# A change to a kernel

A Trainium2 kernel in Tile for eight cores. Each change is traced through the code before it is run; then its result is given, and at the end why.

## The inputs

From the reference program:

~~~python
kernel_name = 'mk_metaformer_d1_conv_nchw256_r4_142b62'
_drawn_inputs = setup_float32
def setup_float32(seed: int=0):
    np.random.seed(seed)
    _w = jnp.asarray
    def _rec_inputs():
        import jax
        import jax.numpy as jnp
        _gk = jax.random.key(0)
        x = -0.0003929 + 0.9999 * jax.random.normal(jax.random.fold_in(_gk, 1), (16, 64, 32, 32), jnp.float32)
        return x
    x = _rec_inputs()
    def _L0_conv_setup():
        import jax, jax.numpy as jnp
        import numpy as np
        from jax import lax
        DN = ('NCHW', 'OHWI', 'NCHW')
        key = jax.random.key(0)
        k1, k2 = jax.random.split(key)
        N, C_IN, H, W, C_OUT, K = (16, 64, 32, 32, 64, 3)
        x = jax.random.normal(k1, (N, C_IN, H, W), dtype=jnp.float32)
        stdv = 1.0 / np.sqrt(C_IN * K * K)
        weight = jax.random.uniform(k2, (C_OUT, K, K, C_IN), dtype=jnp.float32, minval=-stdv, maxval=stdv)
        return {'x': x, 'weight': weight}
    _L0_conv_all = _L0_conv_setup()
    _L0_conv_in = {k: v for k, v in _L0_conv_all.items() if k in ('weight',)}
    del _L0_conv_all
    def _L0_ffn_setup():
        import math
        import jax, jax.numpy as jnp
        import numpy as np
        CAPACITY_FACTOR = 1.25
        TOP_K = 2
        LN_EPS = 1e-05
        def _layer_norm(x, gamma, beta):
            mu = jnp.mean(x, axis=-1, keepdims=True)
            var = jnp.var(x, axis=-1, keepdims=True)
            return (x - mu) * jax.lax.rsqrt(var + LN_EPS) * gamma + beta
        key = jax.random.key(0)
        ks = jax.random.split(key, 4)
        B, S, D, F, E = (8, 1024, 64, 128, 8)
        x = jax.random.normal(ks[0], (B, S, D), dtype=jnp.float32)
        Wr = jax.random.normal(ks[1], (D, E), dtype=jnp.float32) / np.sqrt(D)
        br = jnp.zeros((E,), jnp.float32)
        W1 = jax.random.normal(ks[2], (E, D, F), dtype=jnp.float32) / np.sqrt(D)
        b1 = jnp.zeros((E, F), jnp.float32)
        W2 = jax.random.normal(ks[3], (E, F, D), dtype=jnp.float32) / np.sqrt(F)
        b2 = jnp.zeros((E, D), jnp.float32)
        gamma = jnp.ones((D,), jnp.float32)
        beta = jnp.zeros((D,), jnp.float32)
        return {'x': x, 'Wr': Wr, 'br': br, 'W1': W1, 'b1': b1, 'W2': W2, 'b2': b2, 'gamma': gamma, 'beta': beta}
    _L0_ffn_all = _L0_ffn_setup()
    _L0_ffn_in = {k: v for k, v in _L0_ffn_all.items() if k in ('Wr', 'br', 'W1', 'b1', 'W2', 'b2', 'gamma', 'beta')}
    del _L0_ffn_all
    return {'x': x, 'L0_conv_weight': _L0_conv_in['weight'], 'L0_ffn_Wr': _L0_ffn_in['Wr'], 'L0_ffn_br': _L0_ffn_in['br'], 'L0_ffn_W1': _L0_ffn_in['W1'], 'L0_ffn_b1': _L0_ffn_in['b1'], 'L0_ffn_W2': _L0_ffn_in['W2'], 'L0_ffn_b2': _L0_ffn_in['b2'], 'L0_ffn_gamma': _L0_ffn_in['gamma'], 'L0_ffn_beta': _L0_ffn_in['beta']}
def setup_float32(seed=0):
    import zlib
    import numpy as np
    out = dict(_drawn_inputs(seed))
    spreads = {'L0_ffn_br': (0.0, 0.1),
     'L0_ffn_b1': (0.0, 0.8),
     'L0_ffn_b2': (0.0, 0.8),
     'L0_ffn_gamma': (1.0, 0.6),
     'L0_ffn_beta': (0.0, 0.8)}
    factors = {'L0_ffn_Wr': 8.0}
    for name, (base, spread) in spreads.items():
        noise = np.random.default_rng([zlib.crc32(name.encode()), seed]).standard_normal(out[name].shape)
        drawn = base * np.exp(spread * noise) if base else spread * noise
        out[name] = jnp.asarray(drawn.astype(out[name].dtype))
    for name, factor in factors.items():
        out[name] = (out[name] * factor).astype(out[name].dtype)
    return out
def setup_inputs():
    return {k: jnp.asarray(v).astype(jnp.bfloat16) for k, v in setup_float32(0).items()}
~~~

## The kernel

This version passes the check below.

~~~python
import concourse.bass as bass
import concourse.tile as tile
from concourse import mybir
from concourse.libnrt import PhysicalAddress, get_dma_mask_from_physical, logical_to_physical_core_id
F32 = mybir.dt.float32
BF = mybir.dt.bfloat16
I32 = mybir.dt.int32
U32 = mybir.dt.uint32
ACT = mybir.ActivationFunctionType
ALU = mybir.AluOpType
AX = mybir.AxisListType
ET = mybir.EngineType
GROUPS = [list(range(8))]
WARM = (19, 2, 3, 1)
FILL = 2
EPS_HI = 1.0013580322265625e-05
EPS_LO = 1e-5 - EPS_HI
PIECES = [(0, 0, 256), (0, 256, 256), (1, 0, 256), (1, 256, 256)]
def input_shard_spec():
    return {"x": (("core_a", "core_b", "hbm"), None, None, None)}
def kernel(tc, ins, outs):
    nc = tc.nc
    out = outs[0]
    V, S, P, G = nc.vector, nc.scalar, nc.tensor, nc.gpsimd
    x_d = ins["x"][:, :, :, :].rearrange("n c h w -> (n c) (h w)")
    with tc.sbuf_pool(name="sb", bufs=1) as sb, tc.psum_pool(name="ps", bufs=1) as ps, tc.manual_schedule():
        uid = [0]
        def T(shape, dt, name):
            return sb.tile(shape, dt, name=name, tag=name)
        def PB(shape, dt, bank):
            uid[0] += 1
            return ps.tile(shape, dt, name=f"ps{uid[0]}", tag=f"ps{uid[0]}", offset=2048 * bank)
        half = lambda h: slice(64 * h, 64 * h + 64)
        xs = T([128, 1024], BF, "xs")
        wraw = T([64, 9, 64], BF, "wraw")
        w1z = [T([128, 8, 128], BF, f"w1z{h}") for h in range(2)]
        wr = T([128, 16], BF, "wr")
        gam = T([128, 2], BF, "gam")
        w2 = T([128, 8, 64], BF, "w2")
        b1r = T([8, 128], BF, "b1r")
        b2r = T([8, 64], BF, "b2r")
        br1 = T([1, 8], BF, "br1")
        rwall = T([16, 8], F32, "rwall")
        NP = len(PIECES)
        every = [T([128, 8, n], BF, f"every{k}") for k, (_, _, n) in enumerate(PIECES)]
        mine = [e[:, 0, :] for e in every]
        X0 = 17 * 32
        nc.scalar.dma_start(out=wraw[:], in_=ins["L0_conv_weight"][:, :, :, :].rearrange("o a b i -> o (a b) i"))
        nc.sync.dma_start(out=xs[:, 0:X0], in_=x_d[:, 0:X0])
        nc.sync.dma_start(out=xs[:, X0:1024], in_=x_d[:, X0:1024])
        S.preload_act_table_set("natural_log_exp_and_others")
        warm = T([128, 512], BF, "warm")
        V.memset(warm[:], 0.0)
        V.memset(wr[:], 0.0)
        for h in range(2):
            nc.sync.dma_start(out=wr[half(h), 8 * h:8 * h + 8], in_=ins["L0_ffn_Wr"][:, :])
        nc.sync.dma_start(out=br1[:], in_=ins["L0_ffn_br"][:].unsqueeze(0))
        nc.sync.dma_start(out=w2[:], in_=ins["L0_ffn_W2"][:, :, :].rearrange("e f d -> f e d"))
        nc.sync.dma_start(out=b2r[:], in_=ins["L0_ffn_b2"][:, :])
        nc.sync.dma_start(out=b1r[:], in_=ins["L0_ffn_b1"][:, :])
        for h in range(2):
            nc.sync.dma_start(out=w1z[h][half(h)], in_=ins["L0_ffn_W1"][:, :, :].rearrange("e d f -> d e f"))
        for h in range(2):
            nc.sync.dma_start(out=gam[half(h), 0:1], in_=ins["L0_ffn_gamma"][:].unsqueeze(1))
            nc.sync.dma_start(out=gam[half(h), 1:2], in_=ins["L0_ffn_beta"][:].unsqueeze(1))
        with tc.collective(replica_groups=GROUPS, shared_outs=[rwall[:], *[e[:] for e in every]], sems=1 + 2 * NP) as cc:
            ident = T([128, 128], BF, "ident")
            G.memset(ident[:], 0.0)
            G.affine_select(out=ident[:], in_=ident[:], compare_op=ALU.not_equal, fill=1.0, base=0,
                            pattern=[[-1, 128]], channel_multiplier=1)
            cneg = T([128, 128], BF, "cneg")
            V.memset(cneg[:], 0.0)
            for h in range(2):
                V.memset(cneg[half(h), half(h)], -1.0 / 64)
            bones = T([128, 2], BF, "bones")
            V.memset(bones[:], 0.0)
            for h in range(2):
                V.memset(bones[half(h), h:h + 1], 1.0 / 64)
            onesb = T([1, 512], BF, "onesb")
            V.memset(onesb[:], 1.0)
            eps = T([2, 16], BF, "eps")
            V.memset(eps[:], EPS_LO)
            V.memset(eps[0:1], EPS_HI)
            ones2 = T([2, 128], BF, "ones2")
            V.memset(ones2[:], 1.0)
            capf = T([16, 128], F32, "capf")
            V.memset(capf[:], 1024.0 / 2560.0)
            cm = T([128, 128], BF, "cm")
            V.tensor_tensor(cm[:], cneg[:], ident[:], ALU.add)
            ci = T([64, 2, 2, 64], BF, "ci")
            for k in range(2):
                V.tensor_scalar(ci[:, k, 0], cm[:64, :64], 0.5 - k, None, ALU.mult)
                V.tensor_scalar(ci[:, k, 1], ident[:64, :64], 0.5 - k, None, ALU.mult)
            xb = T([128, 34, 34], BF, "xb")
            xp = T([128, 34, 32], BF, "xp")
            G.memset(xb[:, 0, :], 0.0)
            G.memset(xb[:, 33, :], 0.0)
            G.memset(xb[:, 1:33, 0:1], 0.0)
            G.memset(xb[:, 1:33, 33:34], 0.0)
            G.memset(xp[:, 0, :], 0.0)
            G.memset(xp[:, 33, :], 0.0)
            rr2 = T([128, 2, 18], BF, "rr2")
            G.memset(rr2[:], 0.0)
            id38 = T([128, 128], BF, "id38")
            G.tensor_scalar(id38[:], ident[:], 0.375, None, ALU.mult)
            G.tensor_scalar(wr[:], wr[:], 1.0 / 1024, None, ALU.mult)
            mask = T([2, 2, 8], F32, "mask")
            G.memset(mask[:], 0.5)
            G.affine_select(out=mask[:], in_=mask[:], compare_op=ALU.is_equal, fill=0.0, base=0,
                            pattern=[[-1, 2], [0, 8]], channel_multiplier=1)
            ones2f = T([2, 128], F32, "ones2f")
            G.memset(ones2f[:], 1.0)
            for h in range(2):
                G.memset(w1z[h][half(1 - h)], 0.0)
            b2d = T([8, 2, 64], BF, "b2d")
            for h in range(2):
                G.tensor_copy(b2d[:, h, :], b2r[:])
            w2a = T([128, 8, 32], F32, "w2a")
            G.tensor_tensor(w2a[:], w2[:, :, 0:32], w2[:, :, 32:64], ALU.add)
            n = 16
            while n:
                G.tensor_tensor(w2a[:, :, 0:n], w2a[:, :, 0:n], w2a[:, :, n:2 * n], ALU.add)
                n //= 2
            w2m = T([128, 8], F32, "w2m")
            G.tensor_scalar(w2m[:], w2a[:, :, 0], 1.0 / 64, None, ALU.mult)
            w2c = T([128, 8, 64], BF, "w2c")
            G.tensor_tensor(w2c[:], w2[:], w2m[:].unsqueeze(2).broadcast_to([128, 8, 64]), ALU.subtract)
            gb2 = T([128, 2], F32, "gb2")
            G.tensor_copy(gb2[:], gam[:])
            gamf, betf = gb2[:, 0:1], gb2[:, 1:2]
            wm_ps = PB([128, 512], F32, 7)
            def busy(n, dst, cols=128):
                for _ in range(n):
                    P.matmul(dst[:, 0:cols], warm[:, 0:128], warm[:, 0:cols], start=True, stop=True)
            busy(WARM[0], wm_ps)
            sg = T([64, 12, 64], BF, "sg")
            gp = T([64, 9, 64], BF, "gp")
            sgv = sg[:, 0:9].rearrange("o (a b) i -> o a b i", a=3)
            p1 = T([128, 32, 32], BF, "p1")
            c_ps = [PB([128, 16, 32], F32, 4 + k) for k in range(2)]
            cv = [c[:].rearrange("p a b -> p (a b)") for c in c_ps]
            P.matmul(cv[0], cm[:], xs[:, 0:512], start=True, stop=True)
            P.matmul(cv[1][:, 0:32], cm[:], xs[:, 512:X0], start=True, stop=True)
            busy(WARM[1], wm_ps)
            P.matmul(cv[1][:, 32:512], cm[:], xs[:, X0:1024], start=True, stop=True)
            busy(WARM[2], wm_ps)
            S.activation(sg[:, 0:3], wraw[:, 0:3], ACT.Sign)
            V.tensor_scalar(gp[:, 3:9], wraw[:, 3:9], 0.0, None, ALU.is_gt)
            V.scalar_tensor_tensor(sg[:, 3:9], wraw[:, 3:9], 0.0, gp[:, 3:9], ALU.is_lt, ALU.subtract)
            S.activation(xb[:, 1:17, 1:33], c_ps[0][:], ACT.Sign)
            S.activation(xb[:, 17:18, 1:33], c_ps[1][:, 0:1, :], ACT.Sign)
            V.tensor_tensor(sg[:, 9:12], sgv[:, :, 0], sgv[:, :, 1], ALU.mult)
            V.tensor_tensor(sg[:, 9:12], sg[:, 9:12], sgv[:, :, 2], ALU.mult)
            wtc_ps = [PB([128, 4, 64], F32, b) for b in range(3)]
            wtc = T([128, 12, 64], BF, "wtc")
            wtr = T([128, 12, 64], BF, "wtr")
            def wtrans(dst, which, t):
                for f in range(2):
                    P.matmul(dst[half(f)], sg[:, t], ci[:, 1 if 3 <= t <= 9 else 0, which], start=True, stop=True)
            for t in range(12):
                wtrans(wtc_ps[t // 4][:, t % 4], 0, t)
            for b in range(3):
                S.activation(wtc[:, 4 * b:4 * b + 4], wtc_ps[b][:], ACT.Copy)
            S.activation(xb[:, 18:33, 1:33], c_ps[1][:, 1:16, :], ACT.Sign)
            for a, b in ((0, 17), (17, 32)):
                V.tensor_tensor(p1[:, a:b, :], xb[:, a + 1:b + 1, 0:32], xb[:, a + 1:b + 1, 2:34], ALU.mult)
                V.tensor_tensor(xp[:, a + 1:b + 1, :], p1[:, a:b, :], xb[:, a + 1:b + 1, 1:33], ALU.mult)
            def conv(dst, w, center, q, taps):
                for t in taps:
                    for h in range(2):
                        for f in range(2):
                            r0 = 16 * q + 8 * f
                            if t == 0:
                                lhsT = center[half(h), half(h)]
                                rhs = xs[half(h), r0 * 32:r0 * 32 + 256].rearrange("p (a b) -> p a b", b=32)
                            elif t < 10:
                                kh, kw = divmod(t - 1, 3)
                                lhsT = w[half(h), t - 1, :]
                                rhs = xb[half(h), r0 + kh:r0 + kh + 8, kw:kw + 32]
                            else:
                                lhsT = w[half(h), t - 1, :]
                                rhs = xp[half(h), r0 + t - 10:r0 + t - 2, :]
                            P.matmul(dst[h][half(f)], lhsT, rhs, start=(t == 0), stop=(t == 12), skip_group_check=True)
            c2_ps = [[PB([128, 8, 32], F32, (6 if q == 0 else 4) + h) for h in range(2)] for q in range(2)]
            sm = PB([128, 512], F32, 3)
            v2_ps = [sm[:, 8 * q:8 * q + 8] for q in range(2)]
            g_ps = [PB([128, 64], F32, 6)[:]]
            lgt = PB([128, 24], F32, 7)
            rwb_ps = lgt[:, 0:16]
            ld_ps = lgt[:, 16:24]
            bw_ps = PB([128, 512], F32, 2)
            b_ps = bw_ps[:, 0:24]
            c2b = T([128, 2, 512], BF, "c2b")
            sq2 = T([128, 2, 512], BF, "sq2")
            lv = T([128, 2, 8], F32, "lv")
            gb = T([128, 2, 8, 8], BF, "gb")
            xt = T([128, 2, 512], BF, "xt")
            def add_eps(dst):
                P.matmul(dst, ones2[:], eps[:, 0:dst.shape[1]], start=True, stop=False, skip_group_check=True)
            def variance(dst, blocks):
                for j, b in enumerate(blocks):
                    P.matmul(dst[:, 2 * j:2 * j + 2], b, bones[:], start=False, stop=True, skip_group_check=True)
            def evac(q):
                src = [c2_ps[q][i][:].rearrange("p a b -> p (a b)") for i in range(2)]
                cs = slice(q * 256, q * 256 + 256)
                S.activation(sq2[:, 0, cs], src[0], ACT.Square)
                V.tensor_copy(c2b[:, 1, cs], src[1])
                S.activation(c2b[:, 0, cs], src[0], ACT.Copy)
                V.tensor_tensor(sq2[:, 1, cs], c2b[:, 1, cs], c2b[:, 1, cs], ALU.mult)
            def blocks(q):
                return [(h, q * 256 + b * 128) for h in range(2) for b in range(2)]
            def var2(q):
                variance(v2_ps[q], [sq2[:, h, c:c + 128] for h, c in blocks(q)])
            def rstd2(q):
                S.activation(rr2[:, q].rearrange("p (h c) -> p h c", h=2)[:, :, 0:8:2], lv[:, q].rearrange("p (h c) -> p h c", h=2), ACT.Exp, scale=-0.5)
            def router(q):
                for j, (h, c) in enumerate(blocks(q)):
                    P.matmul(g_ps[q][:, 16 * j:16 * j + 16], c2b[:, h, c:c + 128], wr[:], start=True, stop=True, skip_group_check=True)
                V.tensor_copy(gb[:, q].rearrange("p a b -> p (a b)"), g_ps[q])
            def logits(q):
                if q == 0:
                    P.matmul(lg_ps, onesb[:, 0:2], br1[:], start=True, stop=False, skip_group_check=True)
                for j in range(8):
                    h, b = divmod(j, 4)
                    c = 8 * h + 2 * b
                    P.matmul(lg_ps, rr2[:, q, c:c + 2], gb[:, q, j, :], start=False, stop=(q == 1 and j == 7), skip_group_check=True)
            b1T = T([128, 8], F32, "b1T")
            b2T = T([128, 8], BF, "b2T")
            b2c = T([128, 8], F32, "b2c")
            conv(c2_ps[0], wtc, cm, 0, range(13))
            evac(0)
            add_eps(sm[:, 0:16])
            conv(c2_ps[1], wtc, cm, 1, range(13))
            var2(0)
            evac(1)
            S.activation(lv[:, 0], v2_ps[0], ACT.Ln)
            rstd2(0)
            router(0)
            lg_ps = PB([2, 8], F32, 4)[:]
            g_ps.append(PB([128, 64], F32, 5)[:])
            wtr_ps = [PB([128, n, 64], F32, b) for n, b in ((8, 0), (4, 1))]
            for t in range(12):
                wtrans(wtr_ps[0][:, t] if t < 8 else wtr_ps[1][:, t - 8], 1, t)
            router(1)
            var2(1)
            S.activation(lv[:, 1], v2_ps[1], ACT.Ln)
            rstd2(1)
            logits(0)
            V.tensor_copy(wtr[:, 0:8], wtr_ps[0][:])
            S.activation(wtr[:, 8:12], wtr_ps[1][:], ACT.Copy)
            P.matmul(b_ps[:, 0:8], b1r[:], ident[:8, :8], start=True, stop=True, skip_group_check=True)
            P.matmul(b_ps[:, 8:16], b2d[:].rearrange("e h d -> e (h d)"), ident[:8, :8], start=True, stop=True, skip_group_check=True)
            S.activation(b1T[:], b_ps[:, 0:8], ACT.Copy)
            S.activation(b2T[:], b_ps[:, 8:16], ACT.Copy)
            logits(1)
            x2_ps = [PB([128, 2, 8, 32], F32, h) for h in range(2)]
            x2v = [[x2_ps[h][:, q] for h in range(2)] for q in range(2)]
            m2 = T([2, 1], F32, "m2")
            e2 = T([2, 8], F32, "e2")
            s2 = T([2, 1], F32, "s2")
            q2 = T([2, 1], F32, "q2")
            rw2 = T([2, 8], F32, "rw2")
            V.tensor_reduce(m2[:], lg_ps, AX.X, ALU.max, negate=True)
            S.activation(e2[:], lg_ps, ACT.Exp, bias=m2[:], accum_out=s2[:])
            V.reciprocal(q2[:], s2[:])
            V.tensor_scalar(rw2[:], e2[:], q2[:], None, ALU.mult)
            inc = cc.remote_dma_broadcast_einops(rwall[:], rw2[:], remote_sem=cc.sems[0], repeat="R p f -> S (R p) f")
            rwd = T([2, 2, 8], F32, "rwd")
            V.tensor_tensor(rwd[:], mask[:], rw2[:].unsqueeze(1).broadcast_to([2, 2, 8]), ALU.mult)
            def bcast(dst, cols, idn):
                for i, c in enumerate(cols):
                    b, f = divmod(i, 2)
                    P.matmul(dst[half(f), b * 128:(b + 1) * 128], c.broadcast_to([128, 64]), idn[:], start=True, stop=True)
            conv(x2v[0], wtr, ident, 0, range(2))
            P.matmul(b_ps[:, 16:24], cm[:], b2T[:], start=True, stop=True, skip_group_check=True)
            S.activation(b2c[:], b_ps[:, 16:24], ACT.Copy)
            conv(x2v[0], wtr, ident, 0, range(2, 7))
            rb_ps = [PB([128, 512], F32, b) for b in (4, 5)]
            for h in range(2):
                bcast(rb_ps[h][:], [rr2[:, q, 9 * h + 2 * b:9 * h + 2 * b + 1] for q in range(2) for b in range(4)], ident)
                V.tensor_tensor(xt[:, h], c2b[:, h], rb_ps[h][:], ALU.mult)
            conv(x2v[0], wtr, ident, 0, range(7, 8))
            S.preload_act_table(ACT.Gelu)
            cc.wait_inc(cc.sems[0], inc, acquire=[rwall[:]])
            P.matmul(rwb_ps, ones2f[:], rwd[:].rearrange("p a b -> p (a b)"), start=True, stop=True, skip_group_check=True)
            P.matmul(ld_ps, capf[:], rwall[:], start=True, stop=True, skip_group_check=True)
            conv(x2v[0], wtr, ident, 0, range(8, 13))
            conv(x2v[1], wtr, ident, 1, range(4))
            rc = T([128, 8], F32, "rc")
            V.reciprocal(rc[:], ld_ps)
            z = T([128, 2, 8], F32, "z")
            V.scalar_tensor_tensor(z[:], rc[:].unsqueeze(1).broadcast_to([128, 2, 8]), 1.0, rwb_ps.rearrange("p (a b) -> p a b", a=2), ALU.min, ALU.mult)
            m8 = T([128, 2, 8], F32, "m8")
            ix = T([128, 2, 8], U32, "ix")
            regs = {}
            for h in range(2):
                V.max(m8[:, h], z[:, h])
            V.max_index(ix[:, 0], m8[:, 0], z[:, 0])
            V.max_index(ix[:, 1], m8[:, 1], z[:, 1])
            t8 = T([128, 2, 8], F32, "t8")
            for h in range(2):
                S.activation(t8[:, h], m8[:, h], ACT.Tanh, bias=m8[:, h, 0:1], scale=-1.0)
            def load_regs(h, engine):
                _, vals = nc.values_load_multi_w_load_instructions(
                    ix[0:1, h, 0:2], engines={engine}, min_val=0, max_val=7,
                    skip_runtime_bounds_check_because="max_index over 8 values gives 0..7")
                regs[engine, h] = vals
            load_regs(0, ET.DVE)
            load_regs(1, ET.Pool)
            nt = T([128, 2, 8], F32, "nt")
            rn = T([128, 2, 8], F32, "rn")
            e8 = T([128, 2, 8], F32, "e8")
            s8 = T([128, 2], F32, "s8")
            q8 = T([128, 2], F32, "q8")
            dp = T([128, 2], F32, "dp")
            th = T([128, 2], F32, "th")
            tw = T([128, 2, 2], F32, "tw")
            w2s = T([128, 2, 2, 64], BF, "w2s")
            b2s = T([128, 2], F32, "b2s")
            b2t = T([128, 2], F32, "b2t")
            b2u = T([128, 2], F32, "b2u")
            hb = [[T([128, 2, n], BF, f"hb{k}_{s}") for s in range(2)] for k, (_, _, n) in enumerate(PIECES)]
            sq3 = [T([128, n], BF, f"sqc{k}") for k, (_, _, n) in enumerate(PIECES)]
            u = [T([128, n], BF, f"u{k}") for k, (_, _, n) in enumerate(PIECES)]
            ny = T([128, NP, 8], F32, "ny")
            na = T([128, NP, 8], F32, "na")
            nw = T([128, NP, 8], F32, "nw")
            r3 = T([128, NP, 8], BF, "r3")
            yb = [PB([128, 512], F32, b) for b in (2, 3, 7, 2)]
            y_ps = [b[:, 0:256] for b in yb]
            rb = yb[:2]
            r = []
            h_ps = {}
            def mm1(k, s):
                h, c0, n = PIECES[k]
                h_ps[k, s] = PB([128, 2, 256], F32, (4, 5, 6)[(2 * k + s) % 3])
                for f in range(2):
                    P.matmul(h_ps[k, s][:, f, 0:n], w1z[f][:, bass.ds(regs[ET.PE, h][s], 1), :].rearrange("p a f -> p (a f)"),
                             xt[:, h, c0:c0 + n], start=True, stop=True)
            def gelu(k, s):
                h, c0, n = PIECES[k]
                S.activation(hb[k][s][:], h_ps[k, s][:, :, 0:n], ACT.Gelu, bias=b1T[:, bass.ds(regs[ET.Activation, h][s], 1)])
            def mm2i(k):
                h, c0, n = PIECES[k]
                P.matmul(y_ps[k], ident[:], xt[:, h, c0:c0 + n], start=True, stop=False, skip_group_check=True)
            def mm2(k, s):
                h, c0, n = PIECES[k]
                for f in range(2):
                    P.matmul(y_ps[k][half(f), :], w2s[:, h, s, :], hb[k][s][:, f, :], start=False, stop=(s == 1), skip_group_check=True)
            def bank3(k):
                if k == 2:
                    rb.append(PB([128, 512], F32, 6))
                elif k == 3:
                    rb.append(PB([128, 512], F32, 4))
                r.append(rstd(k))
            def eps3(k):
                add_eps(rb[k][:, 256:260])
            def square(k):
                h, c0, n = PIECES[k]
                S.activation(sq3[k][:], y_ps[k], ACT.Square, bias=b2s[:, h:h + 1])
            def var3(k):
                variance(rb[k][:, 256:264], [sq3[k][:, b:b + 128] for b in range(0, PIECES[k][2], 128)])
            def rstd(k):
                w = 2 * (PIECES[k][2] // 128)
                v, y, a, ww = rb[k][:, 256:256 + w], ny[:, k, 0:w], na[:, k, 0:w], nw[:, k, 0:w]
                steps = [
                    lambda: V.tensor_scalar(y.bitcast(I32), v.bitcast(I32), -0.5, float(0x5F3759DF), ALU.mult, ALU.add),
                    lambda: V.tensor_tensor(a, y, y, ALU.mult),
                    lambda: V.tensor_tensor(ww, a, v, ALU.mult),
                    lambda: V.scalar_tensor_tensor(a, ww, -10.0 / 3, ww, ALU.add, ALU.mult),
                    lambda: V.scalar_tensor_tensor(r3[:, k, 0:w], a, 5.0, y, ALU.add, ALU.mult),
                ]
                def run(n):
                    for _ in range(n):
                        steps.pop(0)()
                return run
            def bc3(k):
                bcast(rb[k][:, 256:512], [r3[:, k, j:j + 1] for j in range(4)], id38)
            def evac3(k, E):
                h, c0, n = PIECES[k]
                if E is S:
                    S.activation(u[k][:], y_ps[k], ACT.Identity, bias=b2g[:, h:h + 1], scale=gamf)
                    return
                V.scalar_tensor_tensor(u[k][:], y_ps[k], b2s[:, h:h + 1], gamf.broadcast_to([128, n]), ALU.add, ALU.mult)
            def scale3(k):
                V.tensor_tensor(u[k][:], u[k][:], rb[k][:, 256:512], ALU.mult)
            def add3(k):
                h, c0, n = PIECES[k]
                x2 = x2_ps[h][:].rearrange("p q a b -> p (q a b)")[:, c0:c0 + n]
                V.scalar_tensor_tensor(mine[k], u[k][:], betf, x2, ALU.add, ALU.add)
            b2g = T([128, 2], F32, "b2g")
            def weights(h):
                E, et = (V, ET.DVE) if h == 0 else (G, ET.Pool)
                for i in range(2):
                    E.tensor_scalar(w2s[:, h, i, :], w2c[:, bass.ds(regs[et, h][i], 1), :].rearrange("p a d -> p (a d)"),
                                    tw[:, h, i:i + 1], None, ALU.mult)
                for i, dst in enumerate((b2t, b2u)):
                    E.tensor_tensor(dst[:, h:h + 1], b2c[:, bass.ds(regs[et, h][i], 1)], tw[:, h, i:i + 1], ALU.mult)
                E.tensor_tensor(b2s[:, h:h + 1], b2t[:, h:h + 1], b2u[:, h:h + 1], ALU.add)
                E.tensor_tensor(b2g[:, h:h + 1], b2s[:, h:h + 1], gamf, ALU.mult)
            for h in range(2):
                V.tensor_scalar(nt[:, h], t8[:, h], 1.0, None, ALU.add)
            for h in range(2):
                V.reciprocal(rn[:, h], nt[:, h])
            for h in range(2):
                V.tensor_tensor_reduce(e8[:, h], rn[:, h], rn[:, h], 1.0, -8.0, ALU.add, ALU.add, s8[:, h:h + 1])
            for h in range(2):
                V.reciprocal(q8[:, h:h + 1], s8[:, h:h + 1])
            for h in range(2):
                V.scalar_tensor_tensor(dp[:, h:h + 1], rn[:, h, 1:2], -1.0, q8[:, h:h + 1], ALU.add, ALU.mult)
            def top2(h):
                S.activation(th[:, h:h + 1], dp[:, h:h + 1], ACT.Tanh)
            def top2w(h):
                for i in range(2):
                    V.tensor_scalar(tw[:, h, i:i + 1], th[:, h:h + 1], i - 0.5, 0.5, ALU.mult, ALU.add)
            mm2i(1)
            mm2i(2)
            load_regs(0, ET.PE)
            load_regs(0, ET.Activation)
            mm1(0, 0)
            mm1(0, 1)
            gelu(0, 0)
            mm1(1, 0)
            mm2i(0)
            conv(x2v[1], wtr, ident, 1, range(4, 7))
            top2(0)
            gelu(0, 1)
            top2w(0)
            mm1(1, 1)
            load_regs(1, ET.PE)
            weights(0)
            gelu(1, 0)
            mm1(2, 0)
            mm2(0, 0)
            load_regs(1, ET.Activation)
            gelu(1, 1)
            mm2(0, 1)
            bank3(0)
            eps3(0)
            mm2(1, 0)
            square(0)
            mm2(1, 1)
            top2(1)
            bank3(1)
            eps3(1)
            var3(0)
            square(1)
            top2w(1)
            conv(x2v[1], wtr, ident, 1, range(7, 10))
            r[0](1)
            r[0](1)
            weights(1)
            gelu(2, 0)
            evac3(0, V)
            var3(1)
            mm1(2, 1)
            r[0](1)
            mm1(3, 0)
            r[1](1)
            r[0](1)
            gelu(2, 1)
            r[1](1)
            mm1(3, 1)
            r[0](1)
            r[1](1)
            evac3(1, V)
            bc3(0)
            gelu(3, 0)
            mm2(2, 0)
            r[1](1)
            mm2(2, 1)
            scale3(0)
            conv(x2v[1], wtr, ident, 1, range(10, 13))
            r[1](1)
            square(2)
            add3(0)
            gelu(3, 1)
            bc3(1)
            bank3(2)
            eps3(2)
            bank3(3)
            eps3(3)
            scale3(1)
            var3(2)
            mm2i(3)
            mm2(3, 0)
            r[2](1)
            mm2(3, 1)
            r[2](1)
            add3(1)
            square(3)
            r[2](1)
            evac3(2, S)
            r[2](1)
            var3(3)
            r[2](1)
            r[3](1)
            evac3(3, S)
            bc3(2)
            r[3](1)
            r[3](1)
            scale3(2)
            r[3](1)
            add3(2)
            r[3](1)
            bc3(3)
            scale3(3)
            add3(3)
            od = out[:, :, :, :].rearrange("(r n) c (q f h) w -> n q f c r (h w)", r=8, q=2, f=2)
            for arm in tc.SwitchCoreId([ET.Pool, ET.SP], n=512):
                rank = arm.logical % 8
                root = logical_to_physical_core_id(arm.logical - rank, arm.node_id_4, trn_type="TRN2")
                pa = PhysicalAddress.from_phys(root)
                me = arm.pa.phys
                if rank:
                    for k in range(NP):
                        for f in range(2):
                            cc.remote_dma(every[k][half(f), rank, :], every[k][half(f), 0, :], remote_sem=cc.sems[1 + 2 * k + f],
                                          pid=pa.pnc, routing_id=pa.rid, dma_engine_mask=get_dma_mask_from_physical(me, root))
                else:
                    srcs = [logical_to_physical_core_id(arm.logical + j, arm.node_id_4, trn_type="TRN2") for j in range(1, 8)]
                    inc = sum(bin(get_dma_mask_from_physical(q, me)).count("1") for q in srcs)
                    def store(k, r0, r1, fs):
                        h, c0, n = PIECES[k]
                        for f in fs:
                            nc.sync.dma_start(out=od[h, c0 // 256, f, :, r0:r1, :], in_=every[k][half(f), r0:r1, :])
                    store(0, 0, 1, range(2))
                    for k in range(NP):
                        for f in range(2):
                            cc.wait_inc(cc.sems[1 + 2 * k + f], inc, acquire=[every[k][half(f), 1:8]])
                            store(k, 0 if k else 1, 8, [f])
~~~

## The check

Each version is built for the chip and then run in the instruction-level simulator with its race detector on. The run must end, and the outputs must be finite and agree with the reference within bounds. A version can fail by a data race, a semaphore race, a deadlock, NaN or inf, wrong values, a read of memory that it has not written, or a refusal by the build. The simulator fills memory that was never written with NaN and refuses most reads of bytes that still belong to an earlier tile. Tile gives a tile its slot at its first write; tiles of one tag take their slots in the order in which the code first writes them, while other ready work may be reordered; a deadlock over slots is found when the kernel is built.

## Change 1, to the kernel above

~~~diff
--- before.py
+++ after.py
@@ -328,8 +328,8 @@
             r3 = T([128, NP, 8], BF, "r3")
             yb = [PB([128, 512], F32, b) for b in (2, 3, 7, 2)]
             y_ps = [b[:, 0:256] for b in yb]
-            rb = yb[:2]
-            r = []
+            rb = dict(enumerate(yb[:2]))
+            r = {}
             h_ps = {}
             def mm1(k, s):
                 h, c0, n = PIECES[k]
@@ -349,10 +349,10 @@
                     P.matmul(y_ps[k][half(f), :], w2s[:, h, s, :], hb[k][s][:, f, :], start=False, stop=(s == 1), skip_group_check=True)
             def bank3(k):
                 if k == 2:
-                    rb.append(PB([128, 512], F32, 6))
+                    rb[k] = PB([128, 512], F32, 6)
                 elif k == 3:
-                    rb.append(PB([128, 512], F32, 4))
-                r.append(rstd(k))
+                    rb[k] = PB([128, 512], F32, 4)
+                r[k] = rstd(k)
             def eps3(k):
                 add_eps(rb[k][:, 256:260])
             def square(k):
@@ -415,16 +415,16 @@
                     V.tensor_scalar(tw[:, h, i:i + 1], th[:, h:h + 1], i - 0.5, 0.5, ALU.mult, ALU.add)
             mm2i(1)
             mm2i(2)
+            mm2i(0)
             load_regs(0, ET.PE)
             load_regs(0, ET.Activation)
             mm1(0, 0)
             mm1(0, 1)
             gelu(0, 0)
-            mm1(1, 0)
-            mm2i(0)
             conv(x2v[1], wtr, ident, 1, range(4, 7))
             top2(0)
             gelu(0, 1)
+            mm1(1, 0)
             top2w(0)
             mm1(1, 1)
             load_regs(1, ET.PE)
@@ -435,67 +435,66 @@
             load_regs(1, ET.Activation)
             gelu(1, 1)
             mm2(0, 1)
+            mm1(2, 1)
+            square(0)
+            mm2(1, 0)
+            mm2(1, 1)
+            top2(1)
+            gelu(2, 0)
+            bank3(1)
+            eps3(1)
             bank3(0)
             eps3(0)
-            mm2(1, 0)
-            square(0)
-            mm2(1, 1)
-            top2(1)
-            bank3(1)
-            eps3(1)
+            top2w(1)
             var3(0)
-            square(1)
-            top2w(1)
             conv(x2v[1], wtr, ident, 1, range(7, 10))
             r[0](1)
-            r[0](1)
+            evac3(0, V)
             weights(1)
-            gelu(2, 0)
-            evac3(0, V)
-            var3(1)
-            mm1(2, 1)
-            r[0](1)
-            mm1(3, 0)
-            r[1](1)
+            square(1)
+            mm1(3, 1)
             r[0](1)
             gelu(2, 1)
-            r[1](1)
-            mm1(3, 1)
+            r[0](1)
+            var3(1)
+            mm1(3, 0)
             r[0](1)
             r[1](1)
+            gelu(3, 1)
+            r[0](1)
+            r[1](1)
+            mm2(2, 0)
             evac3(1, V)
             bc3(0)
-            gelu(3, 0)
-            mm2(2, 0)
+            mm2(2, 1)
             r[1](1)
-            mm2(2, 1)
             scale3(0)
             conv(x2v[1], wtr, ident, 1, range(10, 13))
+            square(2)
             r[1](1)
-            square(2)
-            add3(0)
-            gelu(3, 1)
-            bc3(1)
+            gelu(3, 0)
             bank3(2)
             eps3(2)
+            r[1](1)
+            add3(0)
+            var3(2)
+            mm2i(3)
+            bc3(1)
+            r[2](1)
+            evac3(2, S)
+            r[2](1)
+            mm2(3, 0)
+            scale3(1)
+            mm2(3, 1)
             bank3(3)
             eps3(3)
-            scale3(1)
-            var3(2)
-            mm2i(3)
-            mm2(3, 0)
             r[2](1)
-            mm2(3, 1)
-            r[2](1)
+            square(3)
             add3(1)
-            square(3)
-            r[2](1)
-            evac3(2, S)
             r[2](1)
             var3(3)
             r[2](1)
             r[3](1)
-            evac3(3, S)
             bc3(2)
             r[3](1)
             r[3](1)
@@ -503,6 +502,7 @@
             r[3](1)
             add3(2)
             r[3](1)
+            evac3(3, V)
             bc3(3)
             scale3(3)
             add3(3)
@@ -524,8 +524,8 @@
                         h, c0, n = PIECES[k]
                         for f in fs:
                             nc.sync.dma_start(out=od[h, c0 // 256, f, :, r0:r1, :], in_=every[k][half(f), r0:r1, :])
-                    store(0, 0, 1, range(2))
+                    store(0, 0, 1, [0])
                     for k in range(NP):
                         for f in range(2):
                             cc.wait_inc(cc.sems[1 + 2 * k + f], inc, acquire=[every[k][half(f), 1:8]])
-                            store(k, 0 if k else 1, 8, [f])
+                            store(k, 0 if k or f else 1, 8, [f])
~~~

### Trace

1. Hunks in order.
   - `rb` and `r` become dicts, and `bank3` assigns `rb[k]` and `r[k]`. Banks 6 and 4 are kept for k=2 and k=3.
   - `mm2i(0)` (bank 2) moves ahead of `load_regs(0, ET.PE)`. `mm1(1, 0)` (bank 6) moves behind `gelu(0, 1)`.
   - The tail of the manual order is rewritten. `mm1(2, 1)` comes earlier, `mm1(3, 1)` (bank 5) precedes `mm1(3, 0)` (bank 4), `bank3(1)/eps3(1)` precede `bank3(0)/eps3(0)`, and `square(0)` precedes `eps3(0)`. `evac3(3, V)` replaces `evac3(3, S)` and comes later.
   - Stores: the early one covers only f=0 of row 0, and the loop's start row becomes `0 if k or f else 1`.

2. Dicts. `rb` starts as {0: yb[0], 1: yb[1]}. Does any use precede its entry? `eps3(1)` uses rb[1], present from the start. `r[1]` is set by `bank3(1)`, `r[0]` by `bank3(0)`, and both precede the first `r[0](1)`. `bank3(2)` precedes `eps3(2)`, and `bank3(3)` precedes `eps3(3)`. With lists, calling 1 before 0 would have swapped `r`; keyed assignment does not.

3. Banks of `h_ps`, from `(4, 5, 6)[(2 * k + s) % 3]`: 00→4, 01→5, 10→6, 11→4, 20→5, 21→6, 30→4, 31→5. Each new holder is tested against the old holder's reader:
   - 11 on bank 4 follows gelu(0,0).
   - 20 on bank 5 follows gelu(0,1).
   - 21 on bank 6 follows gelu(1,0).
   - 31 on bank 5 follows gelu(2,0).
   - 30 on bank 4 follows gelu(1,1).
   - rb[2] on bank 6 follows gelu(2,1).
   - rb[3] on bank 4 follows gelu(3,0).

   In each case the last reader stands earlier in the code, and the swapped pair 31/30 is on different banks (5 and 4), so the swap changes no holder's predecessor.

4. Bank 2. `bw_ps` is last read by the `b2c` activation, far above, so `mm2i(0)` can take the bank. `yb[3]` takes bank 2 at `mm2i(3)`. Is `yb[0]` finished by then? Its uses are mm2i(0), mm2(0,0), mm2(0,1), eps3(0), square(0), var3(0), evac3(0, V), the r[0] steps, bc3(0), and `scale3(0)` reading `rb[0][:, 256:512]`; all precede `mm2i(3)`. `add3(0)` reads u[0], betf and x2_ps only. The bank is free at that point.

5. The has_written bits. The Trainium skill (PSUM page) states that a first_mm matmul clears the bits of the whole bank over the quadrants written. `add_eps` has `start=True` and writes 128 partitions, so any unfinished y group in that bank would lose its sum.
   - Bank 2: mm2i(0), mm2(0,0), mm2(0,1) all precede eps3(0).
   - Bank 3: mm2i(1), mm2(1,0), mm2(1,1) precede eps3(1).
   - Banks 6 and 4 hold no y group, and y_ps[2] in bank 7 has no other group during its life.
   - For y_ps[3], mm2i(3) comes after `bc3(0)`, the last start in bank 2 for piece 0.

   Could `bc3(k)` clear eps/variance bits too early? It runs after the variance has been read by the five steps. Sums survive.

6. Counts of the five-step closures.
   - r[0]: after conv 7..10, after mm1(3,1), after gelu(2,1), after mm1(3,0), after gelu(3,1). That is 5, then bc3(0).
   - r[1]: two beside the last two r[0] steps, one after mm2(2,1), one after square(2), one after eps3(2). That is 5, then bc3(1). The first of these follows var3(1).
   - r[2]: two around evac3(2,S), one after eps3(3), one after add3(1), one after var3(3). That is 5, then bc3(2).
   - r[3]: one before bc3(2), two after it, one around scale3(2), one after add3(2). That is 5, then bc3(3).

   No list is popped empty, and no r3 column is broadcast before it is written.

7. Operands per piece. gelu(2,0) now precedes weights(1); it needs only `b1T` and `regs[ET.Activation, 1]`, loaded before gelu(1,1). mm1(2,1) needs `regs[ET.PE, 1]`, loaded after mm1(1,1). mm2(2,0) needs w2s half 1 from GpSimd `weights(1)`, which stands earlier and follows top2w(1). evac3(2,S) reads b2g column 1 from the same call. square(2) reads b2s column 1. mm2(3,0) and mm2(3,1) follow gelu(3,0) and gelu(3,1).

8. `evac3(3, V)`: one PSUM input `y_ps[3]`, a scalar `b2s[:, 1:2]`, an SBUF broadcast gamma, and a bf16 SBUF output. The PSUM page allows VectorE one tensor input from PSUM, and here only y_ps[3] is one. (y+b2)·gamma equals the ScalarE form y·gamma+b2·gamma. It precedes scale3(3), which updates u[3]. The operand rules hold.

9. Is there a cycle among the in-order engines?
   - ScalarE: gelu(1,1), square(0) [needs mm2(0,1)], top2(1), gelu(2,0), square(1), gelu(2,1), gelu(3,1), square(2), gelu(3,0), evac3(2), square(3).
   - TensorE: mm2(0,1), mm1(2,1) [needs gelu(1,0)], mm2(1,·), eps3(1), eps3(0) [needs square(0)], var3(0), conv, mm1(3,1) [needs gelu(2,0)], var3(1) [needs square(1)], mm1(3,0), mm2(2,0), bc3(0), mm2(2,1), conv, eps3(2), var3(2) [needs square(2)], mm2i(3) [needs scale3(0)], bc3(1), mm2(3,·).
   - VectorE: top2w(1) needs top2(1), behind square(0), behind mm2(0,1), behind weights(0), which is earlier on VectorE. scale3(0) needs bc3(0); add3(0) needs the last conv, which waits for nothing later.

   Every wait points backwards in program order, so no loop forms.

10. Same-bank meetings: square(0) against eps3(0), and square(1) against evac3(1,V), share one tile each, whose accesses are tracked per bank; evac3(0,V) in bank 2 and square(1) in bank 3 differ. add3 reads banks 0 and 1 only after conv 10..13. No unordered pair appears.

11. Stores for piece 0: early f=0 rows 0:1; loop f=0 rows 1:8; loop f=1 rows 0:8. Pieces 1 to 3 store 0:8 for both halves. Row 0 of half 1 is written by the local add3(0), a tracked write, while rows 1:8 come under the unchanged wait_inc. Each output row is stored once.

12. Forecast: the riskiest new access is `mm2i(3)` reusing bank 2 before scale3(1); `scale3(0)`, earlier in the order, closes it as the last use of yb[0]. The swap of eps3(0) and eps3(1) is closed by both mm2 pairs preceding them. No fault was found, so a pass is expected.

Verdict before the run: it passes the check (chance of passing: 91 in 100).

### Result

The version passed the check.

## Why change 1 passed

A near version read memory that it had not written, or went out of bounds:

~~~text
concourse.bass_interp.WorkerFailure: Worker process crashed during simulation: 1 (exit code 1), 2 (exit code 1), 3 (exit code 1), 4 (exit code 1), 5 (exit code 1), 6 (exit code 1), 7 (exit code 1), 8 (exit code 1)
Worker 1 raised RuntimeError: Attempt to read data for sbuf tensor r3_645 (id: 97) accessed memory that's uninitialized
(The other workers' errors are in this exception's `raised`, and on stderr.)
~~~

From that version to this one:

~~~diff
--- before.py
+++ after.py
@@ -329,6 +329,6 @@
             yb = [PB([128, 512], F32, b) for b in (2, 3, 7, 2)]
             y_ps = [b[:, 0:256] for b in yb]
-            rb = yb[:2]
-            r = []
+            rb = dict(enumerate(yb[:2]))
+            r = {}
             h_ps = {}
             def mm1(k, s):
@@ -350,8 +350,8 @@
             def bank3(k):
                 if k == 2:
-                    rb.append(PB([128, 512], F32, 6))
+                    rb[k] = PB([128, 512], F32, 6)
                 elif k == 3:
-                    rb.append(PB([128, 512], F32, 4))
-                r.append(rstd(k))
+                    rb[k] = PB([128, 512], F32, 4)
+                r[k] = rstd(k)
             def eps3(k):
                 add_eps(rb[k][:, 256:260])
@@ -525,7 +525,7 @@
                         for f in fs:
                             nc.sync.dma_start(out=od[h, c0 // 256, f, :, r0:r1, :], in_=every[k][half(f), r0:r1, :])
-                    store(0, 0, 1, range(2))
+                    store(0, 0, 1, [0])
                     for k in range(NP):
                         for f in range(2):
                             cc.wait_inc(cc.sems[1 + 2 * k + f], inc, acquire=[every[k][half(f), 1:8]])
-                            store(k, 0 if k else 1, 8, [f])
+                            store(k, 0 if k or f else 1, 8, [f])
~~~

The place most easily broken is the binding between a piece and its rsqrt chain, because the new order calls `bank3(1)` before `bank3(0)`. `r[k] = rstd(k)` with `r = {}` keys each chain by its piece, so `r[0](1)` always runs the steps that read `rb[0]` and fill `r3[:, 0, 0:w]`.

The near version kept `r = []` and `r.append(rstd(k))`. With piece 1 appended first, `r[0]` held piece 1's closure. All five `r[0](1)` calls stand before `bc3(0)`, while only two `r[1](1)` calls do. So `bc3(0)` read `r3[:, 0, j:j + 1]` when piece 0's last step, the only writer of those columns, had not run. That matches the message naming `r3_645` as uninitialized. The rule comes from the check: a version can fail by a read of memory that it has not written, as `bc3(0)`'s matmul read of `r3` does.

The `rb` dict alone changes no content here, since `bank3(2)` still precedes `bank3(3)`. The store edit is also no cure for that message: either split sends row 0 of each half of piece 0 once.

The bank reuse holds too: `scale3(0)`, the last use of `yb[0]`, precedes `mm2i(3)`, and both `mm2(0, ·)` and `mm2(1, ·)` pairs precede the clearing `eps3(0)` and `eps3(1)`.

The trace in hindsight. The forecast was right. Step 2 decided it: keyed assignment survives the swapped `bank3` calls, where lists "would have swapped `r`", as the near version's run confirms.

Step 6 is true. It places one r[1] step "after eps3(2)" and the first two "beside the last two r[0] steps"; the five calls do stand so, and bc3(1) follows, so the count holds. Its r[2] phrase "two around evac3(2,S)" also recounts: 2+1+1+1 = 5.

Step 10 is true as well: in "share one tile each", each pair has its own tile, `yb[0]` and `yb[1]`.

The pass agrees with step 9, which found no cycle among the engines, as far as the simulator shows; no run on a chip is given.

To carry over. When a manual schedule reorders calls that append to a list, check that every later index still names the same item, and count each piece's steps before the first read of what the last step writes.
